# A change to a kernel

A Trainium2 kernel in raw Bass. Each change is traced through the code before it is run; then its result is given, and at the end why.

## The inputs

From the reference program:

~~~python
kernel_name = 'mk_gnn_preln_d2_gnn_r8_9d7b7c'
~~~

The reference program's inputs, by name, type and shape:

~~~text
x: float32 [6250, 96]
src: int32 [106250]
dst: int32 [106250]
edge_attr_96: float32 [106250, 96]
L0_gnn_W_edge: float32 [96, 96]
L0_gnn_b_edge: float32 [96]
L0_gnn_eps: float32 []
L0_gnn_W1: float32 [96, 96]
L0_gnn_b1: float32 [96]
L0_gnn_W2: float32 [96, 96]
L0_gnn_b2: float32 [96]
L1_gnn_Wl: float32 [96, 96]
L1_gnn_bl: float32 [96]
L1_gnn_Wr: float32 [96, 96]
L1_gnn_gamma: float32 [96]
L1_gnn_beta: float32 [96]
~~~

## The kernel

This version passes the check below.

~~~python
from contextlib import ExitStack
import numpy as np
import concourse.bass as bass
from concourse import mybir
ALU = mybir.AluOpType
ACT = mybir.ActivationFunctionType
AX_X = mybir.AxisListType.X
F32 = mybir.dt.float32
I32 = mybir.dt.int32
NODES, D, EDGES = 6250, 96, 106250
NP, NJ = 125, 2
CN = NP * NJ
CHUNKS = NODES // CN
CW = NJ * D
SPLIT = 120
LANES, TPG = 128, 4
GE = LANES * TPG
SLOTS = 8
HALF = SLOTS // 2
TURNS = -(-EDGES // (GE * SLOTS))
GROUPS = TURNS * SLOTS
EPAD = GROUPS * GE
LAG = 3
WIN = 64
GWIN = 512
GWINS = -(-NODES // GWIN)
SUMS = GWINS * GWIN
LN_EPS = BN_EPS = 1e-5
NO_NODE = 1 << 20
LOADS = 5
CPL = CHUNKS // LOADS
TPL = CPL * NJ
W_EDGE, W_1, W_2, W_L, W_R = (D * i for i in range(5))
C_B1, C_BL, C_GAMMA, C_BETA, C_EPS = (5 * D + i for i in range(5))
W_COLS = 5 * D + 5
def graph_layers(nc, x, edge_attr_t, src_blocks, dst_cols, dst_first, weights, identity, out):
    h_dram = nc.dram_tensor("h_rows", [NODES, D], F32).ap()
    h2_dram = nc.dram_tensor("h2_rows", [NODES, D], F32).ap()
    with ExitStack() as ctx:
        def sb(name, shape, dt=F32):
            return ctx.enter_context(nc.sbuf_tensor(name, shape, dt))
        def sem(name):
            return ctx.enter_context(nc.semaphore(name))
        x_nm = sb("x_nm", [NP, CHUNKS * CW])
        h_or_pre = sb("h_or_pre", [NP, NODES])
        h_nm = h_or_pre[:, 0:CHUNKS * CW]
        l1_fm = h_or_pre[0:D, :]
        h_or_rdeg = sb("h_or_rdeg", [D, NODES])
        sums0 = sb("sums0", [D + 1, SUMS])
        sums1 = sb("sums1", [D, SUMS])
        w = sb("w", [D + 1, W_COLS])
        ident = sb("ident", [LANES, LANES])
        ones = sb("ones", [LANES, LANES])
        iota = sb("iota", [LANES, GWIN])
        dst_i = sb("dst_i", [LANES, GROUPS * TPG], I32)
        rel = sb("rel", [LANES, GROUPS * TPG])
        base_i = sb("base_i", [LANES, GROUPS], I32)
        ahead = sb("ahead", [LANES, GROUPS])
        idx = sb("idx", [LANES, 2, HALF * TPG], I32)
        attr = sb("attr", [D + 1, HALF, 2 * GE])
        gat = sb("gat", [LANES, SLOTS, TPG * D])
        pre = sb("pre", [LANES, 2, TPG * D])
        msg = sb("msg", [LANES, 2, TPG * (D + 1)])
        sel = sb("sel", [LANES, 2, TPG * WIN])
        gsel = sb("gsel", [LANES, TPG * GWIN])
        slack = sb("slack", [LANES, 8])
        wide_i = sb("wide_i", [1, 1], I32)
        stats = sb("stats", [NP, TPL, 6])
        moments = sb("moments", [NP, 5, TPL])
        sd = sb("sd", [NP, 2, TPL])
        rstd = sb("rstd", [NP, 2, TPL])
        nmr = sb("nmr", [NP, 2, TPL])
        u = sb("u", [D, CN])
        z = sb("z", [D + 1, CN])
        degrow = sb("degrow", [D + 1, CN])
        h2 = sb("h2", [NP, CW])
        h2t = sb("h2t", [D, CN])
        eps_c = sb("eps_c", [LANES, 1])
        eps1 = sb("eps1", [D + 1, 1])
        bstats = sb("bstats", [D, CHUNKS, 6])
        bmv = sb("bmv", [D, 2])
        bn = sb("bn", [D, 6])
        banks = [ctx.enter_context(nc.psum_tensor(f"bank{i}", [LANES, 512], F32)) for i in range(8)]
        ea_ps, agg_ps = banks[0:2], banks[2:4]
        node_ps = banks[4:8]
        z_ps, y_ps, t_ps, deg_ps = node_ps
        def at(start, size):
            return slice(start, start + size) if isinstance(start, int) else bass.ds(start, size)
        def rows_of(rows, c, n=1):
            return rows.rearrange("(c p j) f -> p c (j f)", p=NP, j=NJ)[:, at(c, n), :]
        def chunk_sums(sums, c, rows):
            return sums[rows, at(c * CN, CN)].rearrange("f (p j) -> f j p", j=NJ)
        def tiles(ap):
            return ap.rearrange("f (j p) -> f j p", p=NP)
        rel3 = rel[:, :].rearrange("p (g k) -> p g k", k=TPG)
        sums = [sums0, sums1]
        sum_rows = [D + 1, D]
        x_in = [sem(f"x_in{i}") for i in range(LOADS)]
        w_in, dst_in = sem("w_in"), sem("dst_in")
        consts_set, ones_set = sem("consts_set"), sem("ones_set")
        test_step, bad_summed, wide_ready = sem("test_step"), sem("bad_summed"), sem("wide_ready")
        var_done, sd_done, scale_done = sem("var_done"), sem("sd_done"), sem("scale_done")
        h_done, h_out, h_turned, h_copied = sem("h_done"), sem("h_out"), sem("h_turned"), sem("h_copied")
        mixed, z_mm, z_done, y_mm, x1_done = (sem(n) for n in ("mixed", "z_mm", "z_done", "y_mm", "x1_done"))
        deg_copied, deg_mm, deg_max, rdeg_done = (
            sem(n) for n in ("deg_copied", "deg_mm", "deg_max", "rdeg_done"))
        var2_done, sd2_done, scale2_done = sem("var2_done"), sem("sd2_done"), sem("scale2_done")
        h2_done, h2_turned, h2_copied = sem("h2_done"), sem("h2_turned"), sem("h2_copied")
        h2_out = sem("h2_out")
        r_mm, r_done = sem("r_mm"), sem("r_done")
        mean_done, l1_mm, l1_done, bstat_done = (
            sem(n) for n in ("mean_done", "l1_mm", "l1_done", "bstat_done"))
        bmv_done, bsd_done, affine_done = sem("bmv_done"), sem("bsd_done"), sem("affine_done")
        y1_done, y1_turned, out_done, stored = (
            sem(n) for n in ("y1_done", "y1_turned", "out_done", "stored"))
        dve_step, node_step = sem("dve_step"), sem("node_step")
        wait_carried = sem("wait_carried")
        half_taken = sem("half_taken")
        idx_in = [[sem(f"idx_in{p}_{h}") for h in range(2)] for p in range(2)]
        gathered = [[sem(f"gathered{p}_{s}") for s in range(SLOTS)] for p in range(2)]
        attr_in = [sem(f"attr_in{q}") for q in range(HALF)]
        ea_done, pre_done, msg_done = sem("ea_done"), sem("pre_done"), sem("msg_done")
        sel_done = [sem(f"sel_done{p}") for p in range(2)]
        agg_done = [sem(f"agg_done{p}") for p in range(2)]
        acc_done = [sem(f"acc_done{p}") for p in range(2)]
        gsel_done = [sem(f"gsel_done{p}") for p in range(2)]
        gagg_done = [sem(f"gagg_done{p}") for p in range(2)]
        gacc_done = [sem(f"gacc_done{p}") for p in range(2)]
        def wait_past(eng, s, i, count):
            if not isinstance(i, int) or count > 0:
                eng.wait_ge(s, count)
        def turns(eng, turn):
            turn(0)
            with eng.Fori(1, TURNS) as i:
                turn(i)
        def turns_with_nodes(eng, group, steps, flush=None):
            def turn(i, nodes):
                for s in range(SLOTS):
                    group(i, s)
                    for step in steps.get(s, ()) if nodes else ():
                        step(i - LAG)
                if flush:
                    flush(i)
            turn(0, False)
            with eng.Fori(1, LAG) as i:
                turn(i, False)
            with eng.Fori(LAG, TURNS) as i:
                turn(i, True)
            for c in range(TURNS - LAG, CHUNKS):
                for s in sorted(steps):
                    for step in steps[s]:
                        step(c)
        def turns_then_nodes(eng, group, steps, after_edges=None):
            def turn(i):
                for s in range(SLOTS):
                    group(i, s)
            turns(eng, turn)
            if after_edges:
                after_edges()
            def chunk(c):
                for s in sorted(steps):
                    for step in steps[s]:
                        step(c)
            chunk(0)
            chunk(1)
            with eng.Fori(2, CHUNKS) as c:
                chunk(c)
        block = ctx.enter_context(nc.Block())
        @block.sync
        def _(sp):
            for i in range(LOADS):
                sp.dma_start(x_nm[0:SPLIT, i * CPL * CW:(i + 1) * CPL * CW].rearrange("p (c n) -> p c n", n=CW),
                             rows_of(x, i * CPL, CPL)[0:SPLIT]).then_inc(x_in[i], 16)
            sp.dma_start(w[:, :], weights[:, :]).then_inc(w_in, 16)
            sp.dma_start(dst_i[:, :], dst_cols[:, :]).then_inc(dst_in, 16)
            sp.dma_start(base_i[:, :], dst_first.to_broadcast([LANES, GROUPS])).then_inc(dst_in, 16)
            def load_idx(p, i, h):
                for s in range(h * HALF, (h + 1) * HALF):
                    wait_past(sp, gathered[p][s], i, i * 16 * TPG)
                    if p == 1 and isinstance(i, int):
                        sp.wait_ge(gathered[0][s], TURNS * 16 * TPG)
                block_at = at(i * 2 + h, 1)
                sp.dma_start(idx[:, h, :], src_blocks[block_at].rearrange("a p k -> (a p) k")
                             ).then_inc(idx_in[p][h], 16)
            def load_turn(i):
                for q in range(HALF):
                    if q % 2 == 0:
                        load_idx(0, i, q // 2)
                    wait_past(sp, ea_done, i, (i - 1) * SLOTS + 2 * q + 2)
                    sp.dma_start(attr[0:D, q, :],
                                 edge_attr_t[:, at(i * (SLOTS * GE) + q * 2 * GE, 2 * GE)]
                                 ).then_inc(attr_in[q], 16)
            load_turn(0)
            for i in range(LOADS):
                sp.wait_ge(h_done, TPL * (i + 1))
                for a, b in ((0, SPLIT), (SPLIT, NP)):
                    sp.dma_start(rows_of(h_dram, i * CPL, CPL)[a:b],
                                 h_nm[a:b, i * CPL * CW:(i + 1) * CPL * CW].rearrange("p (c n) -> p c n", n=CW)
                                 ).then_inc(h_out, 16)
            with sp.Fori(1, TURNS) as i:
                load_turn(i)
            def load_turn1(i):
                for h in range(2):
                    load_idx(1, i, h)
            turns(sp, load_turn1)
            for i in range(LOADS):
                sp.wait_ge(out_done, CPL * (i + 1))
                for a, b in ((0, SPLIT), (SPLIT, NP)):
                    sp.dma_start(rows_of(out, i * CPL, CPL)[a:b],
                                 x_nm[a:b, i * CPL * CW:(i + 1) * CPL * CW].rearrange("p (c n) -> p c n", n=CW)
                                 ).then_inc(stored, 16)
            sp.wait_ge(stored, 32 * LOADS)
        @block.gpsimd
        def _(pool):
            nc.gpsimd.iota(iota[:, :], pattern=[[1, GWIN]], base=0, channel_multiplier=0,
                           allow_small_or_imprecise_dtypes=True).then_inc(consts_set, 1)
            nc.gpsimd.memset(sums0[:, :], 0.0).then_inc(consts_set, 1)
            nc.gpsimd.memset(sums1[:, :], 0.0).then_inc(consts_set, 1)
            def gathers(p, i, table):
                for h in range(2):
                    pool.wait_ge(idx_in[p][h], 16 * (i + 1))
                    wait_past(pool, pre_done if p == 0 else agg_done[1], i, (i - 1) * SLOTS + (h + 1) * HALF)
                    pool.sem_inc(half_taken, 1)
                    for s in range(h * HALF, (h + 1) * HALF):
                        for k in range(TPG):
                            col = (s % HALF) * TPG + k
                            nc.gpsimd.indirect_dma_start(
                                out=gat[:, s, k * D:(k + 1) * D], out_offset=None, in_=table[:, :],
                                in_offset=bass.IndirectOffsetOnAxis(ap=idx[:, h, col:col + 1], axis=0),
                            ).then_inc(gathered[p][s], 16)
            pool.wait_ge(h_out, 32 * LOADS)
            turns(pool, lambda i: gathers(0, i, h_dram))
            pool.wait_ge(h2_out, 32 * CHUNKS)
            turns(pool, lambda i: gathers(1, i, h2_dram))
        @block.tensor
        def _(pe):
            pe.wait_ge(w_in, 32)
            for c in range(CHUNKS):
                pe.wait_ge(h_done, NJ * (c + 1))
                if c >= 4:
                    pe.wait_ge(h_copied, c - 3)
                for j in range(NJ):
                    mm = nc.tensor.transpose(node_ps[c % 4][0:D, j * NP:(j + 1) * NP],
                                             h_nm[:, (c * NJ + j) * D:(c * NJ + j + 1) * D],
                                             ident[0:NP, 0:NP])
                mm.then_inc(h_turned, 1)
            pe.wait_ge(ones_set, 3)
            pe.wait_ge(test_step, 10)
            nc.tensor.matmul(agg_ps[0][0:1, 0:1], slack[:, 5:6], ones[:, 0:1],
                             start=True, stop=True).then_inc(bad_summed, 1)
            pe.wait_ge(wide_ready, 1)
            wide = pe.value_load(wide_i[0:1, 0:1], min_val=0, max_val=LANES)
            def edge_products(i, s):
                if s % 2 == 0:
                    pe.wait_ge(attr_in[s // 2], 16 * (i + 1))
                wait_past(pe, pre_done, i, i * SLOTS + s - 1)
                for k in range(TPG):
                    a = (s % 2) * GE + k * LANES
                    mm = nc.tensor.matmul(ea_ps[s % 2][:, k * D:(k + 1) * D],
                                          attr[:, s // 2, a:a + LANES],
                                          w[:, W_EDGE:W_EDGE + D], start=True, stop=True)
                mm.then_inc(ea_done, 1)
            def messages(p, s, k):
                if p == 0:
                    return msg[:, s % 2, k * (D + 1):(k + 1) * (D + 1)]
                return gat[:, s, k * D:(k + 1) * D]
            def messages_ready(p, i, s):
                if p == 0:
                    pe.wait_ge(msg_done, i * SLOTS + s + 1)
                else:
                    pe.wait_ge(gathered[1][s], 16 * TPG * (i + 1))
            def sum_group(p, i, s):
                messages_ready(p, i, s)
                pe.wait_ge(sel_done[p], i * SLOTS + s + 1)
                wait_past(pe, acc_done[p], i, i * SLOTS + s - 1)
                for k in range(TPG):
                    mm = nc.tensor.matmul(agg_ps[s % 2][0:sum_rows[p], 0:WIN], messages(p, s, k),
                                          sel[:, s % 2, k * WIN:(k + 1) * WIN],
                                          start=(k == 0), stop=(k == TPG - 1))
                mm.then_inc(agg_done[p], 1)
            def sum_group_general(p, i, s):
                messages_ready(p, i, s)
                for v in range(GWINS):
                    n = (i * SLOTS + s) * GWINS + v
                    pe.wait_ge(gsel_done[p], n + 1)
                    wait_past(pe, gacc_done[p], i, n)
                    for k in range(TPG):
                        mm = nc.tensor.matmul(agg_ps[0][0:sum_rows[p], :], messages(p, s, k),
                                              gsel[:, k * GWIN:(k + 1) * GWIN],
                                              start=(k == 0), stop=(k == TPG - 1))
                    mm.then_inc(gagg_done[p], 1)
                pe.wait_ge(gacc_done[p], (i * SLOTS + s + 1) * GWINS)
                pe.nop().then_inc(agg_done[p], 1)
            def first_product(c):
                pe.wait_ge(mixed, c + 1)
                wait_past(pe, z_done, c, c)
                nc.tensor.matmul(z_ps[0:D, 0:CN], w[0:D, W_1:W_1 + D], u[:, :],
                                 start=True, stop=True).then_inc(z_mm, 1)
            def spread_degrees(c):
                pe.wait_ge(deg_copied, c + 1)
                wait_past(pe, deg_max, c, c)
                nc.tensor.matmul(deg_ps[0:D, 0:CN], ones[D:D + 1, 0:D], degrow[D:D + 1, :],
                                 start=True, stop=True).then_inc(deg_mm, 1)
            def second_product(c):
                pe.wait_ge(z_done, c + 1)
                wait_past(pe, x1_done, c, c)
                for j in range(NJ):
                    mm = nc.tensor.matmul(y_ps[0:NP, j * D:(j + 1) * D], z[:, j * NP:(j + 1) * NP],
                                          w[:, W_2:W_2 + D], start=True, stop=True)
                mm.then_inc(y_mm, 1)
            def turn_h2(c):
                pe.wait_ge(h2_done, c + 1)
                wait_past(pe, r_done, c, c)
                for j in range(NJ):
                    mm = nc.tensor.transpose(t_ps[0:D, j * NP:(j + 1) * NP],
                                             h2[:, j * D:(j + 1) * D], ident[0:NP, 0:NP])
                mm.then_inc(h2_turned, 1)
            def root_product(c):
                pe.wait_ge(h2_copied, c + 1)
                nc.tensor.matmul(t_ps[0:D, CN:2 * CN], w[0:D, W_R:W_R + D], h2t[:, :],
                                 start=True, stop=True).then_inc(r_mm, 1)
            def mean_product(c):
                pe.wait_ge(mean_done, c + 1)
                wait_past(pe, l1_done, c, c)
                nc.tensor.matmul(z_ps[0:D, 0:CN], w[0:D, W_L:W_L + D], u[:, :],
                                 start=True, stop=True).then_inc(l1_mm, 1)
            steps0 = {1: [first_product, spread_degrees], 2: [second_product], 5: [turn_h2],
                      6: [root_product]}
            steps1 = {1: [mean_product]}
            def group0(i, s):
                edge_products(i, s)
                sum_group(0, i, s)
            def group0_general(i, s):
                edge_products(i, s)
                sum_group_general(0, i, s)
            with pe.If(wide < 1):
                turns_with_nodes(pe, group0, steps0)
            with pe.Else():
                turns_then_nodes(pe, group0_general, steps0)
            with pe.If(wide < 1):
                turns_with_nodes(pe, lambda i, s: sum_group(1, i, s), steps1)
            with pe.Else():
                turns_then_nodes(pe, lambda i, s: sum_group_general(1, i, s), steps1)
            for c in range(CHUNKS):
                pe.wait_ge(y1_done, c + 1)
                if c >= 4:
                    pe.wait_ge(out_done, c - 3)
                for j in range(NJ):
                    a = c * CN + j * NP
                    mm = nc.tensor.transpose(node_ps[c % 4][0:NP, j * D:(j + 1) * D],
                                             l1_fm[:, a:a + NP], ident[0:D, 0:D])
                mm.then_inc(y1_turned, 1)
        @block.scalar
        def _(act):
            for i in range(LOADS):
                act.dma_start(x_nm[SPLIT:NP, i * CPL * CW:(i + 1) * CPL * CW].rearrange("p (c n) -> p c n", n=CW),
                              rows_of(x, i * CPL, CPL)[SPLIT:NP]).then_inc(x_in[i], 16)
            act.dma_start(ident[:, :], identity[:, :]).then_inc(w_in, 16)
            act.wait_ge(ones_set, 1)
            for i in range(LOADS):
                act.wait_ge(var_done, i + 1)
                if i >= 2:
                    act.wait_ge(scale_done, i - 1)
                nc.scalar.activation(sd[:, i % 2, :], moments[:, 4, :], ACT.Sqrt, scale=1.0 / D,
                                     bias=eps_c[0:NP, :]).then_inc(sd_done, 1)
                act.wait_ge(scale_done, i + 1)
                for t in range(TPL):
                    a = (i * TPL + t) * D
                    nc.scalar.activation(h_nm[:, a:a + D], x_nm[:, a:a + D], ACT.Relu,
                                         bias=nmr[:, i % 2, t:t + 1], scale=rstd[:, i % 2, t:t + 1]
                                         ).then_inc(h_done, 1)
            act.wait_ge(ones_set, 5)
            act.wait_ge(wide_ready, 1)
            wide = act.value_load(wide_i[0:1, 0:1], min_val=0, max_val=LANES)
            def relu_messages(i, s):
                act.wait_ge(pre_done, i * SLOTS + s + 1)
                wait_past(act, agg_done[0], i, i * SLOTS + s - 1)
                nc.scalar.activation(
                    msg[:, s % 2, :].rearrange("p (k f) -> p k f", f=D + 1)[:, :, 0:D],
                    pre[:, s % 2, :].rearrange("p (k f) -> p k f", f=D), ACT.Relu).then_inc(msg_done, 1)
            def relu_z(c):
                act.wait_ge(z_mm, c + 1)
                wait_past(act, y_mm, c, c)
                nc.scalar.activation(z[0:D, :], z_ps[0:D, 0:CN], ACT.Relu,
                                     bias=w[0:D, C_B1:C_B1 + 1]).then_inc(z_done, 1)
            def copy_degrees(c):
                act.wait_ge(mixed, c + 1)
                wait_past(act, deg_mm, c, c)
                nc.scalar.activation(tiles(degrow[D:D + 1, :]), chunk_sums(sums0, c, slice(D, D + 1)),
                                     ACT.Identity).then_inc(deg_copied, 1)
            def sd_h2(c):
                act.wait_ge(var2_done, c + 1)
                nc.scalar.activation(sd[:, 0, 0:NJ], moments[:, 4, 0:NJ], ACT.Sqrt, scale=1.0 / D,
                                     bias=eps_c[0:NP, :]).then_inc(sd2_done, 1)
            def relu_h2(c):
                act.wait_ge(scale2_done, c + 1)
                wait_past(act, h2_turned, c, c)
                wait_past(act, h2_out, c, 32 * c)
                for j in range(NJ):
                    ins = nc.scalar.activation(h2[:, j * D:(j + 1) * D], x_nm[:, at(c * CW + j * D, D)],
                                               ACT.Relu, bias=nmr[:, 0, j:j + 1], scale=rstd[:, 0, j:j + 1])
                ins.then_inc(h2_done, 1)
                act.wait_ge(h2_done, c + 1)
                for a, b in ((0, SPLIT), (SPLIT, NP)):
                    act.dma_start(rows_of(h2_dram, c)[a:b].rearrange("p c n -> p (c n)"),
                                  h2[a:b, :]).then_inc(h2_out, 16)
            def copy_h2(c):
                act.wait_ge(h2_turned, c + 1)
                wait_past(act, r_mm, c, c)
                nc.scalar.activation(h2t[:, :], t_ps[0:D, 0:CN], ACT.Identity).then_inc(h2_copied, 1)
            def root_bias(c):
                act.wait_ge(r_mm, c + 1)
                nc.scalar.activation(l1_fm[:, at(c * CN, CN)], t_ps[0:D, CN:2 * CN], ACT.Identity,
                                     bias=w[0:D, C_BL:C_BL + 1]).then_inc(r_done, 1)
            act.wait_ge(h_out, 32 * LOADS)
            act.wait_ge(h_turned, CHUNKS)
            steps0 = {0: [copy_degrees], 1: [relu_z], 3: [sd_h2], 4: [relu_h2], 5: [copy_h2], 6: [root_bias]}
            with act.If(wide < 1):
                turns_with_nodes(act, relu_messages, steps0)
            with act.Else():
                turns_then_nodes(act, relu_messages, steps0)
            act.wait_ge(bmv_done, 1)
            nc.scalar.activation(bn[:, 0:1], bmv[:, 1:2], ACT.Sqrt, bias=eps_c[0:D, :]).then_inc(bsd_done, 1)
            act.wait_ge(affine_done, 1)
            for c in range(CHUNKS):
                part = l1_fm[:, c * CN:(c + 1) * CN]
                nc.scalar.activation(part, part, ACT.Relu, bias=bn[:, 4:5], scale=bn[:, 2:3]
                                     ).then_inc(y1_done, 1)
        @block.vector
        def _(dve):
            nc.vector.memset(eps_c[:, :], LN_EPS).then_inc(ones_set, 1)
            nc.vector.memset(ones[:, :], 1.0).then_inc(ones_set, 1)
            nc.vector.memset(attr[D:D + 1, :, :], 1.0).then_inc(ones_set, 1)
            nc.vector.memset(z[D:D + 1, :], 1.0).then_inc(ones_set, 1)
            nc.vector.memset(msg[:, :, :], 1.0).then_inc(ones_set, 1)
            dve_steps = [0]
            def in_order(ins):
                dve_steps[0] += 1
                ins.then_inc(dve_step, 1)
                dve.wait_ge(dve_step, dve_steps[0])
            def sums_of_means(n):
                mean_e, m2_e, mean_o, m2_o = (stats[:, 0:n, f] for f in (1, 2, 4, 5))
                nc.vector.tensor_tensor(moments[:, 0, 0:n], mean_e, mean_o, ALU.add)
                nc.vector.tensor_tensor(moments[:, 2, 0:n], m2_e, m2_o, ALU.add)
                return nc.vector.tensor_tensor(moments[:, 1, 0:n], mean_e, mean_o, ALU.subtract)
            def squared_difference(n):
                return nc.vector.tensor_tensor(moments[:, 3, 0:n], moments[:, 1, 0:n], moments[:, 1, 0:n],
                                               ALU.mult)
            def d_times_variance(n):
                return nc.vector.scalar_tensor_tensor(
                    out=moments[:, 4, 0:n], in0=moments[:, 3, 0:n], scalar=D / 4.0,
                    in1=moments[:, 2, 0:n], op0=ALU.mult, op1=ALU.add)
            def minus_mean_rstd(b, n):
                return nc.vector.scalar_tensor_tensor(
                    out=nmr[:, b, 0:n], in0=moments[:, 0, 0:n], scalar=-0.5, in1=rstd[:, b, 0:n],
                    op0=ALU.mult, op1=ALU.mult)
            for i in range(LOADS):
                dve.wait_ge(x_in[i], 32)
                for t in range(TPL):
                    a = (i * TPL + t) * D
                    ins = nc.vector.bn_stats(stats[:, t, :], x_nm[:, a:a + D])
                in_order(ins)
                in_order(sums_of_means(TPL))
                in_order(squared_difference(TPL))
                d_times_variance(TPL).then_inc(var_done, 1)
                dve.wait_ge(sd_done, i + 1)
                if i >= 2:
                    dve.wait_ge(h_done, TPL * (i - 1))
                in_order(nc.vector.reciprocal(rstd[:, i % 2, :], sd[:, i % 2, :]))
                minus_mean_rstd(i % 2, TPL).then_inc(scale_done, 1)
            dve.wait_ge(dst_in, 32)
            dve.wait_ge(consts_set, 3)
            nc.vector.tensor_tensor(rel3, dst_i[:, :].rearrange("p (g k) -> p g k", k=TPG),
                                    base_i[:, :].unsqueeze(2).to_broadcast([LANES, GROUPS, TPG]),
                                    ALU.subtract).then_inc(test_step, 1)
            nc.vector.tensor_tensor(ahead[:, 1:GROUPS], base_i[:, 1:GROUPS], base_i[:, 0:GROUPS - 1],
                                    ALU.subtract).then_inc(test_step, 1)
            dve.wait_ge(test_step, 2)
            full, part = EDGES // LANES, EDGES % LANES
            nc.vector.tensor_reduce(slack[:, 0:1], rel[:, 0:full], AX_X, ALU.min)
            nc.vector.tensor_reduce(slack[:, 6:7], rel[:, 0:full], AX_X, ALU.max)
            nc.vector.tensor_reduce(slack[:, 2:3], ahead[:, 1:GROUPS], AX_X, ALU.min).then_inc(test_step, 1)
            dve.wait_ge(test_step, 3)
            nc.vector.tensor_tensor(slack[0:part, 0:1], slack[0:part, 0:1], rel[0:part, full:full + 1],
                                    ALU.min).then_inc(test_step, 1)
            nc.vector.tensor_tensor(slack[0:part, 6:7], slack[0:part, 6:7], rel[0:part, full:full + 1],
                                    ALU.max).then_inc(test_step, 1)
            taken = TURNS - LAG
            nc.vector.scalar_tensor_tensor(out=ahead[:, 0:taken], in0=iota[:, 0:taken], scalar=-float(CN),
                                           in1=base_i[:, LAG * SLOTS::SLOTS], op0=ALU.mult, op1=ALU.add
                                           ).then_inc(test_step, 1)
            dve.wait_ge(test_step, 6)
            nc.vector.tensor_reduce(slack[:, 7:8], ahead[:, 0:taken], AX_X, ALU.min)
            nc.vector.tensor_scalar(slack[:, 1:2], slack[:, 6:7], -1.0, float(WIN - 1), ALU.mult,
                                    ALU.add).then_inc(test_step, 1)
            dve.wait_ge(test_step, 7)
            nc.vector.tensor_scalar(slack[:, 3:4], slack[:, 7:8], -float(CN), None,
                                    ALU.add).then_inc(test_step, 1)
            dve.wait_ge(test_step, 8)
            nc.vector.tensor_reduce(slack[:, 4:5], slack[:, 0:4], AX_X, ALU.min).then_inc(test_step, 1)
            dve.wait_ge(test_step, 9)
            nc.vector.tensor_scalar(slack[:, 5:6], slack[:, 4:5], 0.0, None, ALU.is_lt).then_inc(test_step, 1)
            for c in range(CHUNKS):
                dve.wait_ge(h_turned, c + 1)
                nc.vector.tensor_copy(h_or_rdeg[:, c * CN:(c + 1) * CN], node_ps[c % 4][0:D, 0:CN]
                                      ).then_inc(h_copied, 1)
            dve.wait_ge(bad_summed, 1)
            nc.vector.tensor_copy(wide_i[0:1, 0:1], agg_ps[0][0:1, 0:1]).then_inc(wide_ready, 1)
            dve.wait_ge(wide_ready, 1)
            wide = dve.value_load(wide_i[0:1, 0:1], min_val=0, max_val=LANES)
            dve.wait_ge(w_in, 32)
            in_order(nc.vector.tensor_scalar(eps1[:, :], w[:, C_EPS:C_EPS + 1], 1.0, None, ALU.add))
            dve.wait_ge(h_copied, CHUNKS)
            def add_gathered(i, s):
                dve.wait_ge(ea_done, i * SLOTS + s + 1)
                dve.wait_ge(gathered[0][s], 16 * TPG * (i + 1))
                wait_past(dve, msg_done, i, i * SLOTS + s - 1)
                nc.vector.tensor_tensor(pre[:, s % 2, :], ea_ps[s % 2][:, 0:TPG * D], gat[:, s, :],
                                        ALU.add).then_inc(pre_done, 1)
            def select(p, i, s):
                wait_past(dve, agg_done[p], i, i * SLOTS + s - 1)
                r = rel[:, at((i * SLOTS + s) * TPG, TPG)]
                nc.vector.tensor_tensor(
                    sel[:, s % 2, :].rearrange("p (k n) -> p k n", n=WIN),
                    iota[:, 0:WIN].unsqueeze(1).to_broadcast([LANES, TPG, WIN]),
                    r.unsqueeze(2).to_broadcast([LANES, TPG, WIN]),
                    ALU.is_equal).then_inc(sel_done[p], 1)
            def add_group(p, i, s):
                g = i * SLOTS + s
                dve.wait_ge(agg_done[p], g + 1)
                start = dve.value_load(base_i[0:1, at(g, 1)], min_val=0, max_val=NODES - 1)
                window = sums[p][0:sum_rows[p], bass.ds(start, WIN)]
                wait_past(dve, acc_done[p], i, g)
                nc.vector.tensor_tensor(window, window, agg_ps[s % 2][0:sum_rows[p], 0:WIN],
                                        ALU.add).then_inc(acc_done[p], 1)
            def group(p):
                def of_slot(i, s):
                    select(p, i, s)
                    if p == 0:
                        add_gathered(i, s)
                    if s > 0:
                        add_group(p, i, s - 1)
                return of_slot
            def group_general(p):
                def of_slot(i, s):
                    if p == 0:
                        add_gathered(i, s)
                    g = i * SLOTS + s
                    first = isinstance(i, int) and g == 0
                    d = dst_i[:, at(g * TPG, TPG)]
                    for v in range(GWINS):
                        n = g * GWINS + v
                        if v > 0 or not first:
                            dve.wait_ge(gagg_done[p], n)
                        nc.vector.scalar_tensor_tensor(
                            out=gsel[:, :].rearrange("p (k n) -> p k n", n=GWIN),
                            in0=iota[:, :].unsqueeze(1).to_broadcast([LANES, TPG, GWIN]),
                            scalar=float(v * GWIN),
                            in1=d.unsqueeze(2).to_broadcast([LANES, TPG, GWIN]),
                            op0=ALU.add, op1=ALU.is_equal).then_inc(gsel_done[p], 1)
                        dve.wait_ge(gagg_done[p], n + 1)
                        if v > 0 or not first:
                            dve.wait_ge(gacc_done[p], n)
                        part = sums[p][0:sum_rows[p], v * GWIN:(v + 1) * GWIN]
                        nc.vector.tensor_tensor(part, part, agg_ps[0][0:sum_rows[p], :],
                                                ALU.add).then_inc(gacc_done[p], 1)
                return of_slot
            def mix(c):
                wait_past(dve, z_mm, c, c)
                nc.vector.scalar_tensor_tensor(
                    out=tiles(u[:, :]), in0=tiles(h_or_rdeg[:, at(c * CN, CN)]), scalar=eps1[0:D, :],
                    in1=chunk_sums(sums0, c, slice(0, D)), op0=ALU.mult, op1=ALU.add).then_inc(mixed, 1)
            def clamp_degrees(c):
                dve.wait_ge(deg_mm, c + 1)
                dve.wait_ge(mixed, c + 1)
                nc.vector.tensor_scalar(h_or_rdeg[:, at(c * CN, CN)], deg_ps[0:D, 0:CN], 1.0, None,
                                        ALU.max).then_inc(deg_max, 1)
            def invert_degrees(c):
                dve.wait_ge(deg_max, c + 1)
                carry_wait()
                part = h_or_rdeg[:, at(c * CN, CN)]
                nc.vector.reciprocal(part, part).then_inc(rdeg_done, 1)
            def residual(c):
                dve.wait_ge(y_mm, c + 1)
                part = x_nm[:, at(c * CW, CW)]
                nc.vector.tensor_tensor(part, part, y_ps[0:NP, 0:CW], ALU.add).then_inc(x1_done, 1)
            def carry_wait():
                dve.sem_inc(wait_carried, 1)
            NODE_STEPS = 4
            def h2_stats(c):
                dve.wait_ge(x1_done, c + 1)
                wait_past(dve, h2_done, c, c)
                carry_wait()
                for j in range(NJ):
                    ins = nc.vector.bn_stats(stats[:, j, :], x_nm[:, at(c * CW + j * D, D)])
                ins.then_inc(node_step, 1)
                dve.wait_ge(node_step, c * NODE_STEPS + 1)
                sums_of_means(NJ).then_inc(node_step, 1)
                dve.wait_ge(node_step, c * NODE_STEPS + 2)
                squared_difference(NJ).then_inc(node_step, 1)
                dve.wait_ge(node_step, c * NODE_STEPS + 3)
                d_times_variance(NJ).then_inc(var2_done, 1)
            def h2_scales(c):
                dve.wait_ge(sd2_done, c + 1)
                nc.vector.reciprocal(rstd[:, 0, 0:NJ], sd[:, 0, 0:NJ]).then_inc(node_step, 1)
                dve.wait_ge(node_step, c * NODE_STEPS + 4)
                minus_mean_rstd(0, NJ).then_inc(scale2_done, 1)
            def mean(c):
                wait_past(dve, l1_mm, c, c)
                nc.vector.tensor_tensor(tiles(u[:, :]), chunk_sums(sums1, c, slice(0, D)),
                                        tiles(h_or_rdeg[:, at(c * CN, CN)]), ALU.mult).then_inc(mean_done, 1)
            def add_root(c):
                dve.wait_ge(l1_mm, c + 1)
                part = l1_fm[:, at(c * CN, CN)]
                nc.vector.tensor_tensor(part, part, z_ps[0:D, 0:CN], ALU.add).then_inc(l1_done, 1)
            def batch_stats(c):
                dve.wait_ge(l1_done, c + 1)
                carry_wait()
                nc.vector.bn_stats(bstats[:, at(c, 1), :].rearrange("f c s -> f (c s)"),
                                   l1_fm[:, at(c * CN, CN)]).then_inc(bstat_done, 1)
            steps0 = {0: [mix], 1: [clamp_degrees, invert_degrees], 2: [residual, h2_stats], 3: [h2_scales]}
            steps1 = {0: [mean], 1: [add_root, batch_stats]}
            def flush(p):
                def of_turn(i):
                    add_group(p, i, SLOTS - 1)
                    dve.wait_ge(acc_done[p], (i + 1) * SLOTS)
                return of_turn
            def all_added(p):
                return lambda: dve.wait_ge(gacc_done[p], GROUPS * GWINS)
            with dve.If(wide < 1):
                turns_with_nodes(dve, group(0), steps0, flush(0))
            with dve.Else():
                turns_then_nodes(dve, group_general(0), steps0, all_added(0))
            dve.wait_ge(r_done, CHUNKS)
            dve.wait_ge(rdeg_done, CHUNKS)
            with dve.If(wide < 1):
                turns_with_nodes(dve, group(1), steps1, flush(1))
            with dve.Else():
                turns_then_nodes(dve, group_general(1), steps1, all_added(1))
            dve.wait_ge(bstat_done, CHUNKS)
            nc.vector.bn_aggr(bmv[:, :], bstats[:, :, :].rearrange("f c s -> f (c s)")).then_inc(bmv_done, 1)
            dve.wait_ge(bsd_done, 1)
            in_order(nc.vector.reciprocal(bn[:, 1:2], bn[:, 0:1]))
            in_order(nc.vector.tensor_tensor(bn[:, 2:3], bn[:, 1:2], w[0:D, C_GAMMA:C_GAMMA + 1], ALU.mult))
            in_order(nc.vector.tensor_tensor(bn[:, 3:4], bn[:, 2:3], bmv[:, 0:1], ALU.mult))
            nc.vector.tensor_tensor(bn[:, 4:5], w[0:D, C_BETA:C_BETA + 1], bn[:, 3:4],
                                    ALU.subtract).then_inc(affine_done, 1)
            for c in range(CHUNKS):
                dve.wait_ge(y1_turned, c + 1)
                part = x_nm[:, c * CW:(c + 1) * CW]
                nc.vector.tensor_tensor(part, part, node_ps[c % 4][0:NP, 0:CW], ALU.add).then_inc(out_done, 1)
def kernel(x, src, dst, edge_attr_96, L0_gnn_W_edge, L0_gnn_b_edge, L0_gnn_eps, L0_gnn_W1, L0_gnn_b1,
           L0_gnn_W2, L0_gnn_b2, L1_gnn_Wl, L1_gnn_bl, L1_gnn_Wr, L1_gnn_gamma, L1_gnn_beta):
    import concourse.bacc as bacc
    from concourse.bass_utils import run_bass_kernel_spmd
    f = np.float32
    attr_t = np.zeros((D, EPAD), f)
    attr_t[:, :EDGES] = np.asarray(edge_attr_96).T
    src_pad = np.zeros(EPAD, np.int32)
    src_pad[:EDGES] = np.asarray(src)
    dst_pad = np.full(EPAD, NO_NODE, np.int32)
    dst_pad[:EDGES] = np.asarray(dst)
    first = np.full(GROUPS, 0, np.int32)
    real = -(-EDGES // GE)
    first[:real] = dst_pad[::GE][:real]
    src_blocks = np.ascontiguousarray(
        src_pad.reshape(2 * TURNS, HALF * TPG, LANES).transpose(0, 2, 1))
    dst_cols = np.ascontiguousarray(dst_pad.reshape(GROUPS * TPG, LANES).T)
    w = np.zeros((D + 1, W_COLS), f)
    for at, mat in ((W_EDGE, L0_gnn_W_edge), (W_1, L0_gnn_W1), (W_2, L0_gnn_W2), (W_L, L1_gnn_Wl),
                    (W_R, L1_gnn_Wr)):
        w[:D, at:at + D] = np.asarray(mat).T
    w[D, W_EDGE:W_EDGE + D] = np.asarray(L0_gnn_b_edge)
    w[D, W_2:W_2 + D] = np.asarray(L0_gnn_b2)
    for at, vec in ((C_B1, L0_gnn_b1), (C_BL, L1_gnn_bl), (C_GAMMA, L1_gnn_gamma), (C_BETA, L1_gnn_beta)):
        w[:D, at] = np.asarray(vec)
    w[:, C_EPS] = np.asarray(L0_gnn_eps)
    arrays = {"x": np.ascontiguousarray(x), "edge_attr_t": attr_t, "src_blocks": src_blocks,
              "dst_cols": dst_cols, "dst_first": first.reshape(1, GROUPS), "weights": w,
              "identity": np.eye(LANES, dtype=f)}
    nc = bacc.Bacc("TRN2", target_bir_lowering=False, num_devices=1)
    aps = [nc.dram_tensor(f"in_{n}", a.shape, mybir.dt.from_np(a.dtype), kind="ExternalInput").ap()
           for n, a in arrays.items()]
    out = nc.dram_tensor("out_0", (NODES, D), F32, kind="ExternalOutput").ap()
    graph_layers(nc, *aps, out)
    r = run_bass_kernel_spmd(nc, [{f"in_{n}": a for n, a in arrays.items()}], core_ids=[0])
    return r.results[0]["out_0"]
~~~

## The check

Each version is built for the chip and then run in the instruction-level simulator with its race detector on. The run must end, and the outputs must be finite and agree with the reference within bounds. A version can fail by a data race, a semaphore race, a deadlock, NaN or inf, wrong values, a read of memory that it has not written, or a refusal by the build. The simulator fills memory that was never written with NaN and refuses most reads of bytes that still belong to an earlier tile.

## Change 1, to the kernel above

~~~diff
--- before.py
+++ after.py
@@ -20,6 +20,7 @@
 TURNS = -(-EDGES // (GE * SLOTS))
 GROUPS = TURNS * SLOTS
 EPAD = GROUPS * GE
+PAIRS = TURNS // 2
 LAG = 3
 WIN = 64
 GWIN = 512
@@ -56,7 +57,7 @@
         rel = sb("rel", [LANES, GROUPS * TPG])
         base_i = sb("base_i", [LANES, GROUPS], I32)
         ahead = sb("ahead", [LANES, GROUPS])
-        idx = sb("idx", [LANES, 2, HALF * TPG], I32)
+        idx = sb("idx", [LANES, 4, HALF * TPG], I32)
         attr = sb("attr", [D + 1, HALF, 2 * GE])
         gat = sb("gat", [LANES, SLOTS, TPG * D])
         pre = sb("pre", [LANES, 2, TPG * D])
@@ -116,8 +117,8 @@
         dve_step, node_step = sem("dve_step"), sem("node_step")
         wait_carried = sem("wait_carried")
         half_taken = sem("half_taken")
-        idx_in = [[sem(f"idx_in{p}_{h}") for h in range(2)] for p in range(2)]
-        gathered = [[sem(f"gathered{p}_{s}") for s in range(SLOTS)] for p in range(2)]
+        idx_in = [sem(f"idx_in{b}") for b in range(4)]
+        gathered = [sem(f"gathered{s}") for s in range(SLOTS)]
         attr_in = [sem(f"attr_in{q}") for q in range(HALF)]
         ea_done, pre_done, msg_done = sem("ea_done"), sem("pre_done"), sem("msg_done")
         sel_done = [sem(f"sel_done{p}") for p in range(2)]
@@ -165,6 +166,8 @@
             chunk(1)
             with eng.Fori(2, CHUNKS) as c:
                 chunk(c)
+        def gathers_by(p, i):
+            return (p * TURNS + i + 1) * TPG * 16
         block = ctx.enter_context(nc.Block())
         @block.sync
         def _(sp):
@@ -174,35 +177,43 @@
             sp.dma_start(w[:, :], weights[:, :]).then_inc(w_in, 16)
             sp.dma_start(dst_i[:, :], dst_cols[:, :]).then_inc(dst_in, 16)
             sp.dma_start(base_i[:, :], dst_first.to_broadcast([LANES, GROUPS])).then_inc(dst_in, 16)
-            def load_idx(p, i, h):
+            def load_idx(p, j, t, h):
                 for s in range(h * HALF, (h + 1) * HALF):
-                    wait_past(sp, gathered[p][s], i, i * 16 * TPG)
-                    if p == 1 and isinstance(i, int):
-                        sp.wait_ge(gathered[0][s], TURNS * 16 * TPG)
-                block_at = at(i * 2 + h, 1)
-                sp.dma_start(idx[:, h, :], src_blocks[block_at].rearrange("a p k -> (a p) k")
-                             ).then_inc(idx_in[p][h], 16)
-            def load_turn(i):
+                    wait_past(sp, gathered[s], j, gathers_by(p, 2 * j + t - 2))
+                sp.dma_start(idx[:, 2 * t + h, :],
+                             src_blocks[at((2 * j + t) * 2 + h, 1)].rearrange("a p k -> (a p) k")
+                             ).then_inc(idx_in[2 * t + h], 16)
+            def load_turn(j, t, last=False):
+                i = 2 * j + t
                 for q in range(HALF):
                     if q % 2 == 0:
-                        load_idx(0, i, q // 2)
+                        after = (0, j, 1) if t == 0 else (1, 0, 0) if last else (0, j + 1, 0)
+                        load_idx(*after, q // 2)
                     wait_past(sp, ea_done, i, (i - 1) * SLOTS + 2 * q + 2)
                     sp.dma_start(attr[0:D, q, :],
                                  edge_attr_t[:, at(i * (SLOTS * GE) + q * 2 * GE, 2 * GE)]
                                  ).then_inc(attr_in[q], 16)
-            load_turn(0)
+            for h in range(2):
+                load_idx(0, 0, 0, h)
+            load_turn(0, 0)
             for i in range(LOADS):
                 sp.wait_ge(h_done, TPL * (i + 1))
                 for a, b in ((0, SPLIT), (SPLIT, NP)):
                     sp.dma_start(rows_of(h_dram, i * CPL, CPL)[a:b],
                                  h_nm[a:b, i * CPL * CW:(i + 1) * CPL * CW].rearrange("p (c n) -> p c n", n=CW)
                                  ).then_inc(h_out, 16)
-            with sp.Fori(1, TURNS) as i:
-                load_turn(i)
-            def load_turn1(i):
-                for h in range(2):
-                    load_idx(1, i, h)
-            turns(sp, load_turn1)
+            load_turn(0, 1)
+            with sp.Fori(1, PAIRS - 1) as j:
+                for t in range(2):
+                    load_turn(j, t)
+            for t in range(2):
+                load_turn(PAIRS - 1, t, last=True)
+            for h in range(2):
+                load_idx(1, 0, 1, h)
+            with sp.Fori(1, PAIRS) as j:
+                for t in range(2):
+                    for h in range(2):
+                        load_idx(1, j, t, h)
             for i in range(LOADS):
                 sp.wait_ge(out_done, CPL * (i + 1))
                 for a, b in ((0, SPLIT), (SPLIT, NP)):
@@ -216,22 +227,29 @@
                            allow_small_or_imprecise_dtypes=True).then_inc(consts_set, 1)
             nc.gpsimd.memset(sums0[:, :], 0.0).then_inc(consts_set, 1)
             nc.gpsimd.memset(sums1[:, :], 0.0).then_inc(consts_set, 1)
-            def gathers(p, i, table):
-                for h in range(2):
-                    pool.wait_ge(idx_in[p][h], 16 * (i + 1))
-                    wait_past(pool, pre_done if p == 0 else agg_done[1], i, (i - 1) * SLOTS + (h + 1) * HALF)
-                    pool.sem_inc(half_taken, 1)
-                    for s in range(h * HALF, (h + 1) * HALF):
-                        for k in range(TPG):
-                            col = (s % HALF) * TPG + k
-                            nc.gpsimd.indirect_dma_start(
-                                out=gat[:, s, k * D:(k + 1) * D], out_offset=None, in_=table[:, :],
-                                in_offset=bass.IndirectOffsetOnAxis(ap=idx[:, h, col:col + 1], axis=0),
-                            ).then_inc(gathered[p][s], 16)
+            def gathers(p, j, table):
+                for t in range(2):
+                    for h in range(2):
+                        pool.wait_ge(idx_in[2 * t + h], 16 * (p * PAIRS + j + 1))
+                        wait_past(pool, pre_done if p == 0 else agg_done[1], j,
+                                  (2 * j + t - 1) * SLOTS + (h + 1) * HALF)
+                        pool.sem_inc(half_taken, 1)
+                        for s in range(h * HALF, (h + 1) * HALF):
+                            for k in range(TPG):
+                                col = (s % HALF) * TPG + k
+                                nc.gpsimd.indirect_dma_start(
+                                    out=gat[:, s, k * D:(k + 1) * D], out_offset=None, in_=table[:, :],
+                                    in_offset=bass.IndirectOffsetOnAxis(
+                                        ap=idx[:, 2 * t + h, col:col + 1], axis=0),
+                                ).then_inc(gathered[s], 16)
+            def pairs(p, table):
+                gathers(p, 0, table)
+                with pool.Fori(1, PAIRS) as j:
+                    gathers(p, j, table)
             pool.wait_ge(h_out, 32 * LOADS)
-            turns(pool, lambda i: gathers(0, i, h_dram))
+            pairs(0, h_dram)
             pool.wait_ge(h2_out, 32 * CHUNKS)
-            turns(pool, lambda i: gathers(1, i, h2_dram))
+            pairs(1, h2_dram)
         @block.tensor
         def _(pe):
             pe.wait_ge(w_in, 32)
@@ -268,7 +286,7 @@
                 if p == 0:
                     pe.wait_ge(msg_done, i * SLOTS + s + 1)
                 else:
-                    pe.wait_ge(gathered[1][s], 16 * TPG * (i + 1))
+                    pe.wait_ge(gathered[s], gathers_by(1, i))
             def sum_group(p, i, s):
                 messages_ready(p, i, s)
                 pe.wait_ge(sel_done[p], i * SLOTS + s + 1)
@@ -513,7 +531,7 @@
             dve.wait_ge(h_copied, CHUNKS)
             def add_gathered(i, s):
                 dve.wait_ge(ea_done, i * SLOTS + s + 1)
-                dve.wait_ge(gathered[0][s], 16 * TPG * (i + 1))
+                dve.wait_ge(gathered[s], gathers_by(0, i))
                 wait_past(dve, msg_done, i, i * SLOTS + s - 1)
                 nc.vector.tensor_tensor(pre[:, s % 2, :], ea_ps[s % 2][:, 0:TPG * D], gat[:, s, :],
                                         ALU.add).then_inc(pre_done, 1)
~~~

### Trace

1. Hunks in order.
 - `PAIRS = TURNS // 2` is added.
 - `idx` grows from 2 to 4 blocks of `HALF * TPG` int32.
 - `idx_in` becomes four semaphores, one per block. `gathered` becomes eight, shared by both passes.
 - `gathers_by(p, i)` gives the count after turn i of pass p.
 - sync: `load_idx` now takes (p, j, t, h), and `load_turn` loads indices one turn ahead. The loops are paired, with a peeled first turn, a peeled last pair and a new pass-1 loop.
 - gpsimd: `gathers` covers two turns per call and reads `idx[:, 2 * t + h]`. `pairs` replaces `turns`.
 - tensor: the pass-1 wait is `gathered[s]` against `gathers_by(1, i)`.
 - vector: `add_gathered` waits for `gathers_by(0, i)`.

2. Constants. GE = 512 and a turn holds 4096 edges. 106250 / 4096 rounds up, so TURNS = 26, which is even. PAIRS = 13, GROUPS = 208, and `src_blocks` has 52 blocks. No turn is dropped by the floor division. The largest block index is (2*12+1)*2+1 = 51, inside 52.

3. Space. `idx` goes from 128 to 256 bytes per partition. The large buffers add up to about 187 KB against the roughly 208 KiB usable that the Trainium skill's SBUF page gives. The semaphore count falls by eight. No space fault.

4. Which turns get indices, and in what order? Before the loops, `load_idx(0, 0, 0, h)` loads turn 0. `load_turn(0, 0)` picks `(0, 0, 1)`, turn 1. `load_turn(0, 1)` picks `(0, 1, 0)`, turn 2. In `Fori(1, 12)`, j = 1 loads turns 3 and 4, and j = 11 loads 23 and 24. The last pair loads `(0, 12, 1)`, turn 25, then `(1, 0, 0)`. After that come `(1, 0, 1)` and j = 1..12 of pass 1, turns 2 to 25. Each turn of each pass is loaded exactly once. Attribute loads cover i = 0, 1, 2..23, 24, 25, also once each.

5. Can an index block be overwritten while gathers still read it? Block 2t+h serves turns of one parity. The load waits for `gathers_by(p, 2 * j + t - 2)`.
 - Turns 0 and 1 of pass 0 give -64 and 0. `wait_past` skips both, and these blocks are fresh.
 - Turn 2 waits for 64, all four gathers of turn 0 on each slot of its half.
 - Turn 25 waits for 24*64, turn 23.
 - Pass 1, turn 0 waits for 25*64: turn 24 of pass 0, the last user of that block.
 - Pass 1, turn 1 waits for 26*64, turn 25. Pass 1, turn 2 waits for 27*64, turn 0 of that pass.
 Every load follows the previous reader, because the full DMA increments are required.

6. Does the pool wait match the loads? `idx_in[2t+h]` receives 16 per pair. The wait is `16 * (p * PAIRS + j + 1)`: 16 at the first, 208 at j = 12 of pass 0, 224 at the first of pass 1, and 416 at the end. Two loads into one block cannot be in flight together, since the later one needs gathers that themselves followed the earlier `idx_in` wait. This matters because the Trainium skill's DMA page says two DMAs sharing a semaphore can fill each other's count; that is closed here.

7. Can `gathered[s]` mix turns? The sync queue may now reach the wait for turn i-2 while turn i-1 is already gathering; the old one-deep scheme never allowed that. For turn i-1, pool first waits for `(2 * j + t - 1) * SLOTS + (h + 1) * HALF`, which is pre_done at 8(i-2)+4 or 8(i-2)+8. Every `pre` result of turn i-2 in that half follows `dve.wait_ge(gathered[s], gathers_by(0, i))` for that turn. All 64 increments of turn i-2 therefore land before turn i-1 issues on slot s. In pass 1 `agg_done[1]` does the same through `messages_ready`. No foreign increment can meet the threshold.

8. The pass boundary on the shared semaphores. Turn 0 of pass 1 has counts -4 and 0, so its slot wait is skipped. `pool.wait_ge(h2_out, 32 * CHUNKS)` stands before it. The last h2 chunk depends on the vector engine's last node steps, which come after all its edge groups on both branches, hence after 26*64 on every slot. Turn 0 then raises the count to 27*64, and the tensor engine waits for (26+0+1)*64 = 27*64. Turn 25 waits for 52*64 = 3328. A pass-0 count cannot release a pass-1 product.

9. The gathered rows in `gat`. Pass 0, turn 1 waits for pre_done 4 and 8. At j = 1, t = 0 the counts are 12 and 16, the groups of turn 1. At turn 25 they are 196 and 200. In pass 1 the same numbers apply to `agg_done[1]`, and the general branch raises that after its sums. Each slot is consumed before being rewritten.

10. Can the read-ahead deadlock the sync queue? In `load_turn` for turn i, the index load waits for gathers of turn i-1. Those need indices of i-1 (loaded while handling i-2), and pre_done for turn i-2 (attributes already issued). The attribute waits ask for ea_done of turn i-1, whose attributes are already issued and whose gathers do not need the loads now blocked. For the first pair, `load_turn(0, 0)` has no positive wait, so the h stores still follow it, and turn 0 gathers start after them. `load_turn(0, 1)` waits for 64 only after those stores. At the end, `(1, 0, 0)` needs turn 24, and `(1, 0, 1)` needs turn 25, whose indices and attributes are all issued. No cycle appears.

11. Build side. `2 * j` with a loop value on the right has a match in `32 * c`. `p * TURNS + i + 1` puts an integer on the left of an addition, which the earlier code did not do; nothing printed says it is refused. The gathers and loads keep their engines, shapes and dtypes: `idx[:, 2 * t + h, col:col + 1]` is still a [128, 1] int32 operand.

12. Forecast. The riskiest access is the load over an index block while gathers may run ahead on the same shared semaphore. It is closed by `wait_past(sp, gathered[s], j, gathers_by(p, 2 * j + t - 2))` together with pool's pre_done or agg_done wait. Small doubts remain over the race detector's handling of a late wait and the new integer-first sums. The expected result is a pass.

Verdict before the run: it passes the check (chance of passing: 87 in 100).

### Result

The version passed the check.

## Why change 1 passed

A near version deadlocked:

~~~text
DeadlockException: Deadlock detected!
simulate(): machine quiescent with 7 timeline(s) still parked — deadlock:
  Core 0: PL waits for SP, SP waits for PL.
  The program has branches, so an instruction said to be still to come may never run.
  Core 0: PL is stuck at I-376 (EventSemaphore, just before kernel.py:238): h_out (Sem116) is 0 and must be >= 160. SP I-87 (DMACopy, kernel.py:203) would add 16, but comes 10 instructions after I-70, where SP is stuck; 9 more instructions would add to it.
[cut]
~~~

From that version to this one:

~~~diff
--- before.py
+++ after.py
@@ -184,18 +184,17 @@
                              src_blocks[at((2 * j + t) * 2 + h, 1)].rearrange("a p k -> (a p) k")
                              ).then_inc(idx_in[2 * t + h], 16)
-            def load_pair(j, last=False):
-                for t in range(2):
-                    i = 2 * j + t
-                    for q in range(HALF):
-                        if q % 2 == 0:
-                            after = (0, j, 1) if t == 0 else (1, 0, 0) if last else (0, j + 1, 0)
-                            load_idx(*after, q // 2)
-                        wait_past(sp, ea_done, i, (i - 1) * SLOTS + 2 * q + 2)
-                        sp.dma_start(attr[0:D, q, :],
-                                     edge_attr_t[:, at(i * (SLOTS * GE) + q * 2 * GE, 2 * GE)]
-                                     ).then_inc(attr_in[q], 16)
+            def load_turn(j, t, last=False):
+                i = 2 * j + t
+                for q in range(HALF):
+                    if q % 2 == 0:
+                        after = (0, j, 1) if t == 0 else (1, 0, 0) if last else (0, j + 1, 0)
+                        load_idx(*after, q // 2)
+                    wait_past(sp, ea_done, i, (i - 1) * SLOTS + 2 * q + 2)
+                    sp.dma_start(attr[0:D, q, :],
+                                 edge_attr_t[:, at(i * (SLOTS * GE) + q * 2 * GE, 2 * GE)]
+                                 ).then_inc(attr_in[q], 16)
             for h in range(2):
                 load_idx(0, 0, 0, h)
-            load_pair(0)
+            load_turn(0, 0)
             for i in range(LOADS):
                 sp.wait_ge(h_done, TPL * (i + 1))
@@ -204,7 +203,10 @@
                                  h_nm[a:b, i * CPL * CW:(i + 1) * CPL * CW].rearrange("p (c n) -> p c n", n=CW)
                                  ).then_inc(h_out, 16)
+            load_turn(0, 1)
             with sp.Fori(1, PAIRS - 1) as j:
-                load_pair(j)
-            load_pair(PAIRS - 1, last=True)
+                for t in range(2):
+                    load_turn(j, t)
+            for t in range(2):
+                load_turn(PAIRS - 1, t, last=True)
             for h in range(2):
                 load_idx(1, 0, 1, h)
~~~

The easiest place to break was the start of the sync queue. `load_turn(0, 0)` loads turn 1's indices. Its counts are `gathers_by(0, -1)` = 0 for the gathers and -6 to 0 for `ea_done`, so `wait_past` skips all of them. The h stores come next. `load_turn(0, 1)` loads turn 2 and needs `gathers_by(0, 0)` = 64 per slot; it stands after those stores.

The near version issued both turns in `load_pair(0)` before the stores. The sync engine then needed turn 0's gathers, while Pool stood at `pool.wait_ge(h_out, 32 * LOADS)`, 160. The message confirms that cycle: h_out is 0 and the DMA that would raise it comes after I-70, where SP is stuck. The printed part does not name SP's semaphore; in the code, the first wait of `load_pair(0)` with a positive count is `gathered[0]` at 64.

The deciding rule comes from the code and the message: the sync queue's stores sit behind its earlier waits. In steady state, turn i's load step waits only for the gathers and the `ea_done` counts of turn i-1, whose indices and attributes are already issued. Block reuse and the shared counts hold as well, through the wait two turns back and Pool's `pre_done` or `agg_done` wait.

On a chip. No chip run of this version is shown, and a pass in the simulator leaves that open.

The trace in hindsight. The forecast was right. Step 10 decided it: it noted that `load_turn(0, 0)` has no positive wait and that `load_turn(0, 1)` "waits for 64 only after those stores", which is exactly what the near version lacked. Recounted: 26 turns, 13 pairs, final gather count 52*64 = 3328, final index count 416, and buffers near 187 KB. Steps 5 to 8 correctly close block reuse and the merged semaphores. Step 11 left the integer-first addition partly to a guess about the builder; the pass settles that it is accepted. The race detector doubt of step 12 is settled for the simulator. The `wide < 1` false branch may not have been run.

To carry over. When a load is moved a turn ahead on an in-order issuing queue, check the peeled first trips: no new wait may stand before a store, later on that queue, which the awaited work itself needs.
